# A change to a kernel

A Trainium2 kernel in raw Bass. Each change is traced through the code before it is run; then its result is given, and at the end why.

## The inputs

From the reference program:

~~~python
kernel_name = 'mk_flamingo_gated_d1_seqx_r2_6e1307'
~~~

The reference program's inputs, by name, type and shape:

~~~text
x: float32 [4, 1024, 2048]
ctx_4096: float32 [4, 64, 2048]
g_xattn: float32 [1]
g_ffn: float32 [1]
L0_xattn_Wq: float32 [2048, 2048]
L0_xattn_bq: float32 [2048]
L0_xattn_Wk: float32 [2048, 2048]
L0_xattn_bk: float32 [2048]
L0_ffn_Wq: float32 [64, 2048]
L0_ffn_Wr: float32 [48, 64]
L0_ffn_aux_keys: float32 [512, 64]
L0_ffn_aux_values: float32 [512, 2048]
L0_ffn_Wvd: float32 [128, 2048]
L0_ffn_Wvu: float32 [2048, 128]
L0_ffn_Wu1: float32 [512, 2048]
L0_ffn_bu1: float32 [512]
L0_ffn_Wu2: float32 [1, 512]
L0_ffn_bu2: float32 [1]
L0_ffn_gate_w1: float32 []
L0_ffn_gate_bias: float32 []
L0_ffn_log_rel: float32 [512]
~~~

## The kernel

This version passes the check below. Parts that the changes do not touch are left out, as marked.

~~~python
from contextlib import ExitStack
import concourse.bass as bass
from concourse import mybir
P = 128
D = 2048
KC = D // P
BATCH, SEQ, NCTX = 4, 1024, 64
TILES = BATCH * SEQ // P
PAIRS = TILES // 2
CR = BATCH * NCTX
HU = 512
BOT, RDIM, NSLOT, VB, TOPK = 64, 48, 512, 128, 8
QN = 512
# ... lines 14 to 18 left out
QC = 2 * NCTX
BW = QC + BOT + UA
CWN = NCTX + BOT + HU
# ... lines 22 to 34 left out
def f32(ap):
    return ap.bitcast(F32)
def past(engine, sem, n):
    if not (isinstance(n, int) and n <= 0):
        engine.wait_ge(sem, n)
def split_product(pe, out, left, right, start, stop, skip=False):
    (lh, ll), (rh, rl) = left, right
    pe.matmul(out, lh, rh, start=start, stop=False, skip_group_check=skip)
    pe.matmul(out, lh, rl, start=False, stop=False, skip_group_check=skip)
    return pe.matmul(out, ll, rh, start=False, stop=stop, skip_group_check=skip)
def at(t, i):
    return t[:, bass.ds(i, 1), :].rearrange("p o n -> p (o n)")
class Memory:
# ... lines 48 to 51 left out
    def ps(self, name, shape=(P, QN), dt=F32):
        return self.ctx.enter_context(self.nc.psum_tensor(f"{self.tag}_{name}", list(shape), dt))
    def sem(self, name):
        return self.ctx.enter_context(self.nc.semaphore(f"{self.tag}_{name}"))
def transpose_group(pe, bank, src, g, ident, rows=P, spread=False):
    for k in range(4):
        c = 4 * g + k
        part = slice(c, D, KC) if spread else slice(c * P, (c + 1) * P)
        ins = pe.transpose(bank[:, k * rows:(k + 1) * rows], src[0:rows, part], ident[0:rows, 0:rows])
    return ins
def keys_block(nc, io, scr, keep):
    with ExitStack() as ctx:
# ... lines 64 to 74 left out
        bank = [m.ps(f"bank{i}") for i in range(GROUPS)]
        kp = [m.ps(f"keys{u}") for u in range(2)]
        ps_small = m.ps("small")
        ps_row, ps_mu, ps_bias = ps_small[:, 0:CR], ps_small[:, CR:2 * CR], ps_small[:, 0:2 * KC]
        quarters_in, rest_in = m.sem("quarters_in"), m.sem("rest_in")
        small_in, ident_zero, ident_done = m.sem("small_in"), m.sem("ident_zero"), m.sem("ident_done")
        diag_done, mu_ready, bias_turned = m.sem("diag_done"), m.sem("mu_ready"), m.sem("bias_turned")
        gates_ready, next_hi = m.sem("gates_ready"), m.sem("next_hi")
        rows_in = [m.sem(f"rows_in{u}") for u in range(2)]
        wq_summed, wq_mean = m.sem("wq_summed"), m.sem("wq_mean")
        turned, hi_done, lo_done = m.sem("turned"), m.sem("hi_done"), m.sem("lo_done")
        product, biased, key_hi = m.sem("product"), m.sem("biased"), m.sem("key_hi")
        dot_done, row_done = m.sem("dot_done"), m.sem("row_done")
# ... lines 88 to 93 left out
        def _(sp):
            for g in range(GROUPS):
                sp.dma_start(crow[0][:, g * QN:(g + 1) * QN],
                             io["ctx"][0:P, g * QN:(g + 1) * QN]).then_inc(quarters_in, 16)
# ... lines 98 to 106 left out
            with sp.Fori(1, KC // 2) as j:
                for u in range(2):
                    sp.wait_ge(turned, C + GROUPS * (2 * j + u - 1))
                    load(sp, 2 * j + u, u)
            load_wq(sp, io, keep, 0)
            for u in range(2):
                sp.wait_ge(turned, C + GROUPS * (KC + u - 1))
# ... lines 114 to 122 left out
        def _(pe):
            pe.wait_ge(ident_done, 2)
            for n in range(C):
# ... lines 126 to 131 left out
                transpose_group(pe, bank[n % GROUPS], crow[n // GROUPS], n % GROUPS, ident,
                                spread=True).then_inc(turned, 1)
            for g in range(GROUPS):
# ... lines 135 to 137 left out
                transpose_group(pe, bank[g], rows[0], g, ident, spread=True).then_inc(turned, 1)
            pe.wait_ge(small_in, 16 * 7)
            pe.transpose(ps_bias[:, 0:2 * KC], raw[:], ident[0:2 * KC, 0:2 * KC]).then_inc(bias_turned, 1)
            def body(j, first=False, last=False):
                for u in range(2):
# ... lines 143 to 145 left out
                    for g in range(GROUPS):
                        pe.wait_ge(lo_done, C + GROUPS * n + g + 1)
                        for c in range(4 * g, 4 * g + 4):
                            ins = split_product(pe, kp[u][:, 0:CR], (T[u][0][:, c, :], T[u][1][:, c, :]),
# ... lines 150 to 156 left out
                        transpose_group(pe, bank[g], rows[1 - u], g, ident, spread=True).then_inc(turned, 1)
# ... lines 158 to 171 left out
        def _(act):
            def parts_hi(n, u):
                for g in range(GROUPS):
                    act.wait_ge(turned, C + GROUPS * n + g + 1)
                    act.activation(T[u][0][:, 4 * g:4 * g + 4, :],
                                   bank[g][:].rearrange("p (k n) -> p k n", k=4),
                                   ACT.Copy).then_inc(hi_done, 1)
            def key_parts(n, u):
                act.wait_ge(biased, n + 1)
                act.activation(KT[0][:, bass.ds(n, 1), :].rearrange("p o n -> p (o n)"), kf[u][:],
                               ACT.Copy).then_inc(key_hi, 1)
# ... lines 183 to 191 left out
            for n in range(C):
                act.wait_ge(turned, n + 1)
                act.activation(ctx_part(n, 0), bank[n % GROUPS][:].rearrange("p (k n) -> p k n", k=4),
                               ACT.Copy).then_inc(hi_done, 1)
# ... lines 196 to 203 left out
        def _(dve):
# ... lines 205 to 210 left out
            def key_parts(n, u):
                dve.wait_ge(product, n + 1)
                dve.tensor_scalar(kf[u][:], kp[u][:, 0:CR], bias[:, bass.ds(n, 1)], None,
                                  ALU.add).then_inc(biased, 1)
                dve.drain()
                dve.scalar_tensor_tensor(dot[:], kf[u][:], bias[:, bass.ds(KC + n, 1)], dot[:],
                                         ALU.mult, ALU.add).then_inc(dot_done, 1)
                dve.wait_ge(key_hi, n + 1)
                hi = f32(KT[0][:, bass.ds(n, 1), :]).rearrange("p o n -> p (o n)")
                dve.tensor_tensor(KT[1][:, bass.ds(n, 1), :].rearrange("p o n -> p (o n)"), kf[u][:], hi,
# ... lines 221 to 239 left out
            for r in range(2):
                for k in range(4):
                    dve.bn_stats(stats[r][:, k, :], crow[r][:, k * QN:(k + 1) * QN])
# ... lines 243 to 262 left out
def wq_sum(act, keep, n):
    rows = keep["rows"][wq_slot(n)]
    act.wait_ge(keep["wq_in"][n % WQ_RING], 16 * (n // WQ_RING + 1))
    return act.activation(rows[:], rows[:], ACT.Copy, accum_out=keep["wq_sum"][:, n:n + 1])
# ... lines 267 to 271 left out
def wq_low(dve, keep, n):
    hi, lo = (t[:].rearrange("p c x -> p (c x)") for t in keep["T"][n % 2])
    return dve.scalar_tensor_tensor(lo, keep["rows"][wq_slot(n)][:], keep["wq_nmean"][:, n:n + 1], f32(hi),
                                    ALU.add, ALU.subtract)
def score_weights_block(nc, io, scr, keep):
    with ExitStack() as ctx:
# ... lines 278 to 281 left out
        shifted, summed, cent_hi, cent_lo = m.sem("shifted"), m.sem("summed"), m.sem("cent_hi"), m.sem("cent_lo")
        bank = [m.ps(f"mt{i}") for i in range(KC // 2)]
        row_summed, row_mean = m.sem("row_summed"), m.sem("row_mean")
        hi_done, lo_done, used, product = m.sem("hi_done"), m.sem("lo_done"), m.sem("used"), m.sem("product")
        out_hi, out_lo = m.sem("out_hi"), m.sem("out_lo")
        block = ctx.enter_context(nc.Block())
        HALVES = [slice(h * KC // 2, (h + 1) * KC // 2) for h in range(2)]
# ... lines 289 to 304 left out
        def _(pool):
# ... lines 306 to 308 left out
            pool.tensor_tensor(cent, cent, f32(ctxT[1][:]), ALU.add).then_inc(summed, 1)
# ... lines 310 to 315 left out
        def _(act):
# ... lines 317 to 324 left out
            for n in range(1, KC):
# ... lines 326 to 328 left out
                if n == 6:
                    act.wait_ge(summed, 1)
                if n in (6, 7):
                    act.activation(ctxT[0][:, HALVES[n - 6], :], cent[:, HALVES[n - 6], :],
                                   ACT.Copy).then_inc(cent_hi, 1)
            for b in range(KC // 2):
                act.wait_ge(product, b + 1)
                act.activation(out[0][:, 2 * b:2 * b + 2, :], bank[b][:].rearrange("p (c n) -> p c n", c=2),
                               ACT.Copy).then_inc(out_hi, 1)
# ... lines 338 to 359 left out
        def _(pe):
            def step(n, u, first=False, last=False):
                hi, lo = T[u]
                if not first:
                    pe.wait_ge(lo_done, n)
                for c in range(KC):
                    ins = split_product(pe, bank[c // 2][:, (c % 2) * CR:(c % 2 + 1) * CR],
                                        (hi[:, c, :], lo[:, c, :]),
# ... lines 368 to 395 left out
def ffn_block(nc, io, scr, keep):
    with ExitStack() as ctx:
# ... lines 398 to 411 left out
        bank = [m.ps(f"bank{i}") for i in range(GROUPS)]
        ps_av, ps_small, ps_rk, ps_g = m.ps("av"), m.ps("small"), m.ps("rk"), m.ps("g")
        rows_in = keep["ffn_in"]
        small_in, late_in, wvu_stored = m.sem("small_in"), m.sem("late_in"), m.sem("wvu_stored")
        turned, hi_done, lo_done = m.sem("turned"), m.sem("hi_done"), m.sem("lo_done")
        product, av_out, av_turned, av_kept = m.sem("product"), m.sem("av_out"), m.sem("av_turned"), m.sem("av_kept")
        keys_turned, keys_out, wr_turned, wr_out = (m.sem("keys_turned"), m.sem("keys_out"),
                                                    m.sem("wr_turned"), m.sem("wr_out"))
        wr2_done, ak2_done = m.sem("wr2_done"), m.sem("ak2_done")
        rk_ready, rk_out, g_ready = m.sem("rk_ready"), m.sem("rk_out"), m.sem("g_ready")
        slot_f32, slot_hi = m.sem("slot_f32"), m.sem("slot_hi")
        rs1, rs2, q2s = keep["rs1"], keep["rs2"], keep["q2s"]
        row_sum, row_nmean = m.sb("row_sum", [P, 1]), m.sb("row_nmean", [P, 1])
        centred = m.sem("centred")
# ... lines 426 to 434 left out
        def _(sp):
            sp.dma_start(wr[:], io["Wr"]).then_inc(small_in, 16)
            sp.dma_start(ak[:], io["aux_keys"].rearrange("(t p) b -> p t b", p=P)).then_inc(small_in, 16)
            for half in range(2):
                sp.dma_start(logr[BOT:BOT + 2, half * NSLOT:(half + 1) * NSLOT],
                             io["log_rel"].rearrange("(a n) -> a n", a=1).broadcast_to([2, NSLOT])
                             ).then_inc(small_in, 16)
            for n in range(FFN_RING, len(jobs)):
                sp.wait_ge(turned, GROUPS * (n - FFN_RING + 1))
# ... lines 444 to 448 left out
            sp.dma_start(scr["wvu"], wvuT.rearrange("p c n -> p (c n)")).then_inc(wvu_stored, 16)
            for u, load in ((2, load_blocks), (3, load_rows)):
                last = max(n for n in range(len(jobs)) if ffn_buffer(n) == u)
                sp.wait_ge(turned, GROUPS * (last + 1))
# ... lines 453 to 455 left out
        def _(pe):
# ... lines 457 to 463 left out
            for n, (r, _) in enumerate(jobs):
# ... lines 465 to 468 left out
                for g in range(GROUPS):
                    if n:
                        pe.wait_ge(lo_done, GROUPS * (n - 1) + g + 1)
                    transpose_group(pe, bank[g], rows[ffn_buffer(n)], g, ident, r,
                                    n in CENTRED_JOBS).then_inc(turned, 1)
                if n in PRODUCTS:
                    pe.wait_ge(lo_done, GROUPS * n)
                    for c in range(KC):
                        ins = split_product(pe, ps_av[:, 0:2 * P], (wvd[0][:, c, :], wvd[1][:, c, :]),
# ... lines 478 to 502 left out
        def _(act):
            def centre(n):
                own, r = rows[ffn_buffer(n)], jobs[n][0]
                act.wait_ge(rows_in[ffn_buffer(n)], 16 * (n // FFN_RING + 1))
                act.activation(own[0:r, :], own[0:r, :], ACT.Copy, accum_out=row_sum[0:r, :])
                act.drain()
                act.activation(row_nmean[0:r, :], row_sum[0:r, :], ACT.Copy, scale=-1.0 / D)
# ... lines 510 to 512 left out
            for n, (r, dst) in enumerate(jobs):
# ... lines 514 to 523 left out
                for g in range(GROUPS):
                    act.wait_ge(turned, GROUPS * n + g + 1)
                    act.activation(dst[0][:, 4 * g:4 * g + 4, :],
                                   bank[g][:, 0:4 * r].rearrange("p (k n) -> p k n", k=4),
                                   ACT.Copy).then_inc(hi_done, 1)
                if n == 2:
                    act.wait_ge(small_in, 16 * 4)
                    act.activation(wr2[:, 0:BOT], wr[:], ACT.Copy)
                    act.activation(wr2[:, BOT:2 * BOT], wr[:], ACT.Copy).then_inc(wr2_done, 1)
                    act.activation(ak2[:, :, 0:BOT], ak[:], ACT.Copy, scale=0.125)
                    act.activation(ak2[:, :, BOT:2 * BOT], ak[:], ACT.Copy, scale=0.125).then_inc(ak2_done, 1)
                if n == 7:
                    act.wait_ge(slot_f32, 2)
                    act.activation(rs1[:, 0:NSLOT], gate2, ACT.Copy)
                    act.activation(rs1[:, NSLOT:2 * NSLOT], akT8, ACT.Copy)
                    act.activation(rs2[BOT:BOT + 2, :], logr[BOT:BOT + 2, :], ACT.Copy).then_inc(slot_hi, 1)
        @block.vector
        def _(dve):
            dve.memset(q2s[BOT:BOT + 2, :].bitcast(F32), 1.0)
            for n, (r, dst) in enumerate(jobs):
                if n == CENTRED_JOBS[0]:
                    dve.wait_ge(keep["mt_out"], MT_STORED)
                for g in range(GROUPS):
                    turned_group = bank[g][:, 0:4 * r].rearrange("p (k n) -> p k n", k=4)
                    if n == WVU:
                        dve.wait_ge(turned, GROUPS * n + g + 1)
# ... lines 550 to 587 left out
def load_blocks(sp, io, keep, t):
    view = io["x"].rearrange("(t k j) (q f) -> t q j k f", k=P // LANES, j=LANES, q=QUADS)
    for q in range(QUADS):
        sp.dma_start(keep["blocks"][q * LANES:(q + 1) * LANES, :].rearrange("j (k f) -> j k f", f=QN),
# ... lines 592 to 595 left out
def join_batch_b(sp, scr, done, part, k):
    sp.dma_start(scr["b"][part, :, :, :, k, :],
                 scr[("mt", "cent")[k]][part].rearrange("(p c) (b n) -> p c b n", c=KC, n=NCTX)).then_inc(done, 16)
def load_joined_b(sp, scr, keep, b):
    for part in range(2):
        sp.dma_start(f32(keep["bw"][part][:, :, 0:2 * NCTX]),
                     scr["b"][part, :, :, bass.ds(b, 1), :, :].rearrange("p c o k n -> p c (o k n)")
                     ).then_inc(keep["b_in"], 16)
def load_ctx(sp, scr, keep, b):
    for half in range(2):
        sp.dma_start(f32(keep["ctx_out"][1][half * NCTX:(half + 1) * NCTX, b % 2, :]),
                     scr["ctx"][b * NCTX:(b + 1) * NCTX, :]).then_inc(keep["ctx_in"][b % 2], 16)
def context_high(act, keep, done, b):
    hi, raw = keep["ctx_out"]
    act.wait_ge(keep["ctx_in"][b % 2], 32 * (b // 2 + 1))
    act.activation(hi[:, b % 2, :], f32(raw[:, b % 2, :]), ACT.Copy).then_inc(done, 1)
def context_low(engine, keep, high_done, done, b):
    hi, raw = keep["ctx_out"]
    engine.wait_ge(high_done, b + 1)
    engine.tensor_tensor(raw[:, b % 2, :], f32(raw[:, b % 2, :]), f32(hi[:, b % 2, :]),
                         ALU.subtract).then_inc(done, 1)
def load_batch_b(sp, scr, keep, b):
    for part in range(2):
        for k, name in enumerate(("mt", "cent")):
            sp.dma_start(f32(keep["bw"][part][:, :, k * NCTX:(k + 1) * NCTX]),
                         scr[name][part].rearrange("(p c) n -> p c n", c=KC)[:, :, bass.ds(b * NCTX, NCTX)]
                         ).then_inc(keep["b_in"], 16)
def token_block(nc, io, scr, keep):
    with ExitStack() as ctx:
# ... lines 625 to 628 left out
        xT = [tuple(z[:, i * D:(i + 1) * D].rearrange("p (c n) -> p c n", n=P) for i in range(2)) for z in keep["Z"]]
# ... lines 630 to 640 left out
        neg_s, e1, junk, junk2 = (rest[:, 3 * P + k * NCTX:3 * P + (k + 1) * NCTX] for k in range(4))
# ... lines 642 to 651 left out
        bank = [m.ps(f"bank{i}") for i in range(2)]
        psA, psB = m.ps("hidden_sum"), [m.ps(f"b_sum{u}") for u in range(2)]
        psR, psS, psM = m.ps("router"), m.ps("slots"), m.ps("small")
        cT, tgx = keep["ctxT"], keep["tgx"]
        gram_ps, wide_ps = [psR, psM], [psS, psB[1]]
        spare_z = keep["z"][:].rearrange("p t v -> p (t v)")[:, TILES * VB - 4 * CWN:TILES * VB]
# ... lines 658 to 660 left out
        S = {n: m.sem(n) for n in (
            "cw_product", "cw_padded", "cw_scaled", "cw_high", "cw_low", "cw_stored", "cw_in", "joined", "turned", "x_hi",
# ... lines 663 to 670 left out
        v = {n: hw[:, k * TILES:(k + 1) * TILES] for k, n in enumerate(names)}
        total, rowsum, half_bu2 = (hw[:, len(names) * TILES + k:len(names) * TILES + k + 1] for k in range(3))
# ... lines 673 to 676 left out
        def load_batch_cw(sp, b):
            for half in range(2):
                sp.dma_start(f32(cw1[half * NCTX:(half + 1) * NCTX, :]),
                             scr["cw"][0, bass.ds(b * NCTX, NCTX), :]).then_inc(S["cw_in"], 16)
            sp.dma_start(f32(cw2[0:NCTX, :]), scr["cw"][1, bass.ds(b * NCTX, NCTX), :]).then_inc(S["cw_in"], 16)
        def load_tile(sp, t):
            sp.wait_ge(S["turned"], G * t)
# ... lines 684 to 687 left out
        def _(sp):
# ... lines 689 to 713 left out
            sp.wait_ge(S["turned"], G * TILES)
            load_x(sp, io, keep["out_rows"], keep["out_x_in"], 0, 0)
            sp.wait_ge(S["squares"], TILES)
            load_x(sp, io, keep["out_rows"], keep["out_x_in"], 1, 1)
            sp.wait_ge(S["c_sum"], TILES)
            sp.wait_ge(keep["ctx_stored"], 16)
            load_ctx(sp, scr, keep, 0)
            sp.dma_start(f32(keep["wvu_out"][1]), scr["wvu"]).then_inc(keep["wvu_in"], 16)
# ... lines 722 to 725 left out
        def _(pe):
            def b_part(t, u, g):
                pe.wait_ge(S["x_lo"], G * t + g + 1)
                for c in range(4 * g, 4 * g + 4):
                    ins = split_product(pe, psB[u][:, 0:BW], (xT[u][0][:, c, :], xT[u][1][:, c, :]),
                                        (bw[0][:, c, :], bw[1][:, c, :]), c == 0, c == KC - 1, True)
                return ins
            def a_part(t, u, g, first):
                if g == 0 and not first:
                    pe.wait_ge(S["hidden"], t)
                for c in range(4 * g, 4 * g + 4):
                    split_product(pe, psA[:, 0:UB], (xT[u][0][:, c, :], xT[u][1][:, c, :]),
# ... lines 738 to 763 left out
            def tile(t, u, late=True, late_z_too=True, first=False, second=False, j=None):
# ... lines 765 to 791 left out
                for out, n0, n1 in ((psB[u][:, NCTX:BW], 0, CWN - UB), (psA[:, 0:UB], CWN - UB, CWN)):
# ... lines 793 to 798 left out
            def context_products(r):
                for c in range(KC):
                    left = tuple(cT[i][:, c, r * P:(r + 1) * P] for i in range(2))
                    split_product(pe, gram_ps[r][:, 0:P], left, left, c == 0, c == KC - 1, True)
                    split_product(pe, gram_ps[r][:, P:P + BOT + UA], left,
                                  (bw[0][:, c, QC:BW], bw[1][:, c, QC:BW]), False, c == KC - 1, True)
                    ins = split_product(pe, wide_ps[r][:, 0:UB], left, (wu[0][:, c, :], wu[1][:, c, :]), c == 0,
# ... lines 806 to 817 left out
            late_turn_w(TILES - 2)
            late_query(TILES - 1)
            late_z(TILES - 2)
            late_route(TILES - 1)
            late_turn_w(TILES - 1)
            late_z(TILES - 1, last=True)
# ... lines 824 to 826 left out
        def _(act):
            def x_hi(t, u, g):
                act.wait_ge(S["turned"], G * t + g + 1)
                act.activation(xT[u][0][:, 4 * g:4 * g + 4, :], bank[g % 2][:].rearrange("p (k n) -> p k n", k=4),
                               ACT.Copy).then_inc(S["x_hi"], 1)
# ... lines 832 to 838 left out
            def late_q_hi(t):
                act.wait_ge(S["q_turned"], t + 1)
                past(act, S["routed"], t)
                act.activation(qS[:], q_turned_ps, ACT.Copy)
                act.activation(q2s[0:BOT, :], q_turned_ps[0:BOT, :], ACT.Copy).then_inc(S["q_hi"], 1)
            def att_hi(t):
                act.wait_ge(S["att_turned"], t + 1)
                act.activation(attS[:], att_turned_ps, ACT.Copy).then_inc(S["att_hi"], 1)
# ... lines 847 to 849 left out
            def late_w_out(t):
                act.wait_ge(S["w_turned"], t + 1)
                past(act, S["z_sum"], t)
                act.activation(wT, psR[:], ACT.Copy).then_inc(S["w_out"], 1)
# ... lines 854 to 856 left out
            def row_sum(t, u):
                act.wait_ge(keep["plain_in"], 16 * t + 16)
                act.activation(plain[:], plain[:], ACT.Copy, accum_out=rsum[u][:]).then_inc(S["row_sum"], 1)
# ... lines 860 to 885 left out
            def context_hi(r):
                act.wait_ge(S["cw_scaled"], r + 1)
                act.activation(cw_hi[r], cw[r], ACT.Copy).then_inc(S["cw_high"], 1)
# ... lines 889 to 902 left out
            tile(TILES - 2, 0)
            tile(TILES - 1, 1, last=True)
            t = TILES - 1
# ... lines 906 to 917 left out
            act.activation(keep["wvu_out"][0], f32(keep["wvu_out"][1]), ACT.Copy).then_inc(keep["wvu_hi"], 1)
# ... lines 919 to 921 left out
        def _(pool):
            def power(out, in_, tmp):
                pool.tensor_tensor(tmp, in_, keep["eps"][:], ALU.add)
# ... lines 925 to 948 left out
            def keep_att(t, u):
                pool.wait_ge(S["att"], t + 1)
                pool.tensor_copy(keep["att"][:, bass.ds(t, 1), :].rearrange("p o n -> p (o n)"),
                                 att2[u][:, 0:NCTX]).then_inc(S["kept_att"], 1)
# ... lines 953 to 956 left out
            pool.memset(f32(cw2[NCTX:P, :]), 0.0).then_inc(S["cw_padded"], 1)
# ... lines 958 to 979 left out
            tile(TILES - 2, 0)
            tile(TILES - 1, 1, last=True)
            late(TILES - 1, 1)
            late_keep(TILES - 1, 1)
        @block.vector
        def _(dve):
            def turn_x(t, g):
                dve.transpose(bank[g % 2][:].rearrange("p (c k j) -> p c k j", c=4, j=LANES),
                              blocks[:].rearrange("p (k i c) -> p c k i", k=P // LANES, c=KC)[:, 4 * g:4 * g + 4]
                              ).then_inc(S["turned"], 1)
# ... lines 990 to 995 left out
            def soft_scores(t, u, batch):
# ... lines 997 to 1001 left out
                dve.scalar_tensor_tensor(neg_s, psB[u][:, 0:NCTX], nscale[:, 0:1], at(keep["bq_rows"], batch),
# ... lines 1003 to 1005 left out
            def soft_att(t, u, first):
# ... lines 1007 to 1011 left out
                dve.tensor_scalar(att2[u][:, 0:NCTX], e1, einv[:, 0:1], None, ALU.mult)
                dve.tensor_scalar(att2[u][:, NCTX:2 * NCTX], e1, einv[:, 0:1], None,
                                  ALU.mult).then_inc(S["att"], 1)
            def att_lo(t):
                dve.wait_ge(S["att_hi"], t + 1)
                dve.tensor_tensor(attS[NCTX:P, :], att_turned_ps[NCTX:P, :], f32(attS[NCTX:P, :]),
                                  ALU.subtract).then_inc(S["att_lo"], 1)
            def late_stats(t, u, batch, first):
# ... lines 1020 to 1022 left out
                dve.tensor_tensor_reduce(junk, psB[u][:, NCTX:2 * NCTX], att2[u][:, 0:NCTX],
                                         keep["cov_scale"][:, 0:1], mvk[u][:, 1:2],
                                         ALU.mult, ALU.add, st2[u][:, 1:2]).then_inc(S["var1"], 1)
                dve.scalar_tensor_tensor(junk2, att2[u][:, 0:NCTX], 1.0, at(keep["mu_scaled"], batch),
                                         ALU.mult, ALU.mult, accum_out=shift[:])
                dve.drain()
                dve.tensor_tensor(st2[u][:, 0:1], shift[:], mvk[u][:, 0:1], ALU.add)
            def late_scale(t, u):
# ... lines 1031 to 1034 left out
                dve.scalar_tensor_tensor(hid[:, 0:UA], psB[u][:, QC + BOT:BW], st2[u][:, 2:3], keep["bu1"][:, 0:UA],
                                         ALU.mult, ALU.add)
                dve.scalar_tensor_tensor(hid[:, UA:HU], psA[:, 0:UB], st2[u][:, 2:3], keep["bu1"][:, UA:HU], ALU.mult,
                                         ALU.add).then_inc(S["hidden"], 1)
# ... lines 1039 to 1042 left out
            def late_poly(t):
                dve.wait_ge(S["square"], t + 1)
                dve.tensor_scalar(act1, act1, 0.044715, 1.0, ALU.mult, ALU.add).then_inc(S["poly"], 1)
            def late_slots(t):
# ... lines 1047 to 1054 left out
                dve.tensor_tensor_reduce(ws, psS[:], picked, 1.0, -3.0e38, ALU.add, ALU.max, wmax[:])
                dve.drain()
                dve.tensor_scalar(wneg[:], wmax[:], -1.0, None, ALU.mult).then_inc(S["slots"], 1)
            def late_learned(t, u):
                dve.wait_ge(S["tanh"], t + 1)
                dve.wait_ge(S["hw"], t + 1)
                dve.scalar_tensor_tensor(act1, act1, 1.0, hw, ALU.add, ALU.mult,
# ... lines 1062 to 1069 left out
            def gates():
# ... lines 1071 to 1074 left out
                dve.wait_ge(S["kept_stats"], TILES + 1)
                dve.tensor_scalar(half_bu2, keep["bu2"][:], 0.5, None, ALU.mult).then_inc(S["half_bias"], 1)
                op(dve.tensor_scalar, v["ve"], var, EPS, None, ALU.add)
                op(dve.reciprocal, v["ve"], v["ve"])
                op(dve.tensor_tensor, v["ratio"], v["ve"], var, ALU.mult)
                dve.tensor_scalar(v["one_plus"], v["ratio"], 1.0, None, ALU.add).then_inc(S["ready"], 1)
# ... lines 1081 to 1084 left out
                op(dve.tensor_tensor, v["dist"], v["dist"], v["flat"], ALU.add)
# ... lines 1086 to 1088 left out
                op(dve.tensor_tensor, v["log"], v["log"], v["flat"], ALU.add)
                op(dve.tensor_tensor, v["log"], v["log"], v["ratio"], ALU.mult)
                dve.tensor_reduce(rowsum, v["log"], AX.X, ALU.add).then_inc(S["log_summed"], 1)
                dve.wait_ge(S["all_summed"], 1)
                op(dve.tensor_scalar, total, ps_total[:, 0:1], 1.0 / (TILES * P), 1.0e-6, ALU.mult, ALU.add)
# ... lines 1094 to 1096 left out
                op(dve.tensor_scalar, v["u"], v["th"], 1.25, 1.25, ALU.mult, ALU.add)
                op(dve.tensor_tensor, v["u"], v["u"], v["log"], ALU.add)
                op(dve.tensor_scalar, v["u"], v["u"], 0.0, 5.0, ALU.max, ALU.min)
                op(dve.tensor_scalar, v["u"], v["u"], -TAU_LOW, 1.0 / (TAU_HIGH - TAU_LOW), ALU.add, ALU.mult)
                op(dve.tensor_scalar, v["u"], v["u"], 0.0, 1.0, ALU.max, ALU.min)
                dve.tensor_scalar(v["u"], v["u"], keep["w1"][:, 0:1], keep["gb"][:, 0:1], ALU.mult,
                                  ALU.add).then_inc(S["squashed"], 1)
# ... lines 1104 to 1107 left out
                op(dve.tensor_scalar, v["gate"], v["gate"], 0.5, 0.5, ALU.mult, ALU.add)
# ... lines 1109 to 1112 left out
                op(dve.tensor_scalar, keep["f_x"][:], v["u"], 1.0, None, ALU.add)
# ... lines 1114 to 1128 left out
                    x_lo(t + 1, 1 - u, 0)
                    x_lo(t + 1, 1 - u, 1)
                soft_scores(t, u, j // 4)
                if first:
                    turn_ready(t + 1)
                    turn_x(t + 1, 0)
                    turn_x(t + 1, 1)
                elif not last:
                    turn_x(t + 1, 2)
                soft_att(t, u, first or second)
                if late_z_too:
                    late_z(t - 2)
                if first:
                    x_lo(t + 1, 1 - u, 0)
                    x_lo(t + 1, 1 - u, 1)
                    dve.drain()
                    turn_x(t + 1, 2)
                if not last:
                    turn_x(t + 1, 3)
                if late:
                    late_slots(t - 1)
                if not last:
                    x_lo(t + 1, 1 - u, 2)
                    x_lo(t + 1, 1 - u, 3)
                att_lo(t)
                if late:
                    late_learned(t - 1, 1 - u)
            def context_scale(r):
                dve.wait_ge(S["cw_product"], r + 1)
                dve.tensor_scalar(cw[r][:, CWN - UB:CWN], wide_ps[r][:, 0:UB], tgx[:, 0:1], None, ALU.mult)
                dve.tensor_scalar(cw[r][:, NCTX:CWN - UB], gram_ps[r][:, P:P + BOT + UA], tgx[:, 0:1], None,
                                  ALU.mult)
                for k in range(2):
                    own = slice(k * NCTX, (k + 1) * NCTX)
                    ins = dve.tensor_scalar(cw[r][own, 0:NCTX], gram_ps[r][own, own], tgx[own, 0:1], 0.5,
                                            ALU.mult, ALU.mult)
                ins.then_inc(S["cw_scaled"], 1)
            def context_lo(r):
                dve.wait_ge(S["cw_high"], r + 1)
                dve.tensor_tensor(cw_lo[r], cw[r], f32(cw_hi[r]), ALU.subtract).then_inc(S["cw_low"], 1)
            dve.tensor_scalar(keep["cov_scale"][:], keep["tgx"][:], 2.0 / D, None, ALU.mult)
            context_scale(0)
            turn_ready(0)
            turn_x(0, 0)
            turn_x(0, 1)
            context_lo(0)
            dve.wait_ge(S["cw_product"], 2)
            for g in range(G):
                x_lo(0, 0, g)
                if g < 2:
                    dve.drain()
                    turn_x(0, g + 2)
            context_scale(1)
            context_lo(1)
            tile(0, 0, 0, late=False, late_z_too=False, first=True)
            tile(1, 1, 0, late_z_too=False, second=True)
            for u in range(2):
                tile(2 + u, u, 1)
            with dve.Fori(2, PAIRS - 1) as j:
                for u in range(2):
                    tile(2 * j + u, u, j)
            tile(TILES - 2, 0, PAIRS - 1)
            tile(TILES - 1, 1, PAIRS - 1, last=True)
            t, u = TILES - 1, 1
            late_stats(t, u, BATCH - 1, False)
            late_scale(t, u)
            late_q_lo(t)
            late_poly(t)
            late_z(t - 1)
            late_slots(t)
            late_learned(t, u)
            gates()
            late_z(t)
def output_block(nc, io, scr, keep):
    with ExitStack() as ctx:
        m = Memory(nc, ctx, "ob")
        ident = keep["ident"]
        (ctx1, ctx2), wvu = keep["ctx_out"], keep["wvu_out"]
        RING = OUT_RING
        x = keep["out_x"]
# ... lines 1209 to 1216 stand in the diff
        block = ctx.enter_context(nc.Block())
        xout = io["out"].rearrange("(t p) d -> t p d", p=P)
        PER_BATCH = TILES // BATCH
        @block.sync
        def _(sp):
            for s in (RING - 2, RING - 1):
                load_x(sp, io, x, x_in, s, s)
            for t in range(RING, TILES):
                b, k = divmod(t, PER_BATCH)
                if k == PER_BATCH - 1 and b + 1 < BATCH:
                    sp.wait_ge(S["summed"], 4 * PER_BATCH * b)
                    load_ctx(sp, scr, keep, b + 1)
                sp.wait_ge(stored[t % RING], 16 * (t // RING))
                load_x(sp, io, x, x_in, t, t % RING)
        @block.tensor
        def _(pe):
            def turn(t, u):
# ... lines 1234 to 1261 stand in the diff
                act.activation(x[s][:], x[s][:], ACT.Identity, bias=keep["f_0"][:, t:t + 1],
                               scale=keep["f_x"][:, t:t + 1]).then_inc(S["affine"], 1)
            def store(t, s):
                act.wait_ge(S["added"], 4 * t + 4)
                act.dma_start(xout[t], x[s][:]).then_inc(stored[s], 16)
            hi(0, 0)
            affine(0, 0)
            for t in range(TILES):
                if t + 1 < TILES:
                    hi(t + 1, (t + 1) % 2)
                    affine(t + 1, (t + 1) % RING)
                store(t, t % RING)
                b, k = divmod(t, PER_BATCH)
                if k == 4 and b + 1 < BATCH:
                    context_high(act, keep, keep["ctx_hi"], b + 1)
            for s in range(RING):
                act.wait_ge(stored[s], 16 * (TILES // RING))
        @block.vector
        def _(dve):
            def scale(t, u):
                f_att, f_z = keep["f_att"][:, t:t + 1], keep["f_z"][:, t:t + 1]
                for half in range(2):
                    dve.tensor_scalar(az[u][:, half * NCTX:(half + 1) * NCTX], keep["att"][:, t, :], f_att, None,
                                      ALU.mult)
# ... lines 1286 to 1292 stand in the diff
            def add(t, s, n):
                dve.wait_ge(S["summed"], 4 * t + n + 1)
# ... lines 1295 to 1301 stand in the diff
                s, u, ahead = t % RING, t % 2, t + 1 < TILES
                if ahead:
                    scale(t + 1, 1 - u)
                add(t, s, 0)
                add(t, s, 1)
                if ahead:
                    lo(t + 1, 1 - u)
                add(t, s, 2)
                add(t, s, 3)
                b, k = divmod(t, PER_BATCH)
                if k == 5 and b + 1 < BATCH:
                    context_low(dve, keep, keep["ctx_hi"], keep["ctx_lo"], b + 1)
def gated_cross_attention_and_memory(nc, io):
    scr = {
        "mt": nc.dram_tensor("scratch_mt", [2, D, CR], F32).ap(),
        "cent": nc.dram_tensor("scratch_centred", [2, D, CR], F32).ap(),
        "b": nc.dram_tensor("scratch_b", [2, P, KC, BATCH, 2, NCTX], F32).ap(),
        "cw": nc.dram_tensor("scratch_cw", [2, CR, CWN], F32).ap(),
        "ctx": nc.dram_tensor("scratch_ctx", [CR, D], F32).ap(),
        "wvu": nc.dram_tensor("scratch_wvu", [P, D], F32).ap(),
    }
    with ExitStack() as outer:
        m = Memory(nc, outer, "k")
        keep = {
            "ident": m.sb("ident", [P, P]), "ones": m.sb("ones", [P, P]),
            "mu_all": m.sb("mu_all", [P, CR]), "mu_scaled": m.sb("mu_scaled", [P, BATCH, NCTX]),
            "bq_rows": m.sb("bq_rows", [P, BATCH, NCTX]), "bias_cols": m.sb("bias_cols", [P, 2 * KC]),
            "stats": m.sb("stats", [P, TILES, 4]),
            "att": m.sb("att", [P, TILES, NCTX]), "z": m.sb("z", [P, TILES, VB]),
            "rows": [m.sb(f"rows{u}", [P, D]) for u in range(FFN_RING)],
            "Z": [m.sb(f"turned{i}", [P, KC * CR], F32R) for i in range(2)],
        }
        way_out = m.sb("way_out", [P, 2 * CWN], F32R)
        keep["out_rows"] = keep["rows"][2:] + keep["rows"][:2]
        keep["blocks"], keep["plain"] = keep["rows"][2:]
        keep["cw_hi"] = [way_out[:, r * CWN:(r + 1) * CWN] for r in range(2)]
        keep["ctxT"] = [z[:].rearrange("p (c n) -> p c n", n=CR) for z in keep["Z"]]
        for n in ("tgx", "tgf", "w1", "gb", "bu2", "minus_half", "inv_d", "eps", "cov_scale"):
            keep[n] = m.sb(n, [P, 1])
        for n in ("f_x", "f_0", "f_att", "f_z"):
            keep[n] = m.sb(n, [P, TILES])
        for n in ("ctx_hi", "ctx_lo", "ctx_stored", "cent_out", "b_in", "wvu_in", "wvu_hi", "wvu_lo",
                  "mt_out", "blocks_in", "plain_in"):
            keep[n] = m.sem(n)
        for n, count in (("wq_in", WQ_RING), ("ffn_in", FFN_RING), ("ctx_in", 2),
                         ("out_x_in", OUT_RING)):
            keep[n] = [m.sem(f"{n}{i}") for i in range(count)]
        with ExitStack() as first:
            m = Memory(nc, first, "a")
            keep["cent"] = m.sb("cent", [P, KC, CR], F32R)
            keep["KT"] = [m.sb("KT0", [P, KC, CR], F32R)]
            keep["T"] = [[m.sb("T00", [P, KC, P], F32R)], []]
            m.sb("filler", [P, KC * (BW + UB) - 2 * KC * CR - KC * P])
            keep["mt_low"] = m.sb("mt_low", [P, KC, CR], F32R)
            keep["KT"].append(m.sb("KT1", [P, KC, CR], F32R))
            keep["T"][0].append(m.sb("T01", [P, KC, P], F32R))
            keep["T"][1] += [m.sb(f"T1{i}", [P, KC, P], F32R) for i in range(2)]
            keep["wq_sum"], keep["wq_nmean"] = m.sb("wq_sum", [P, KC]), m.sb("wq_nmean", [P, KC])
            keys_block(nc, io, scr, keep)
            score_weights_block(nc, io, scr, keep)
        with ExitStack() as second:
            own = keep["out_rows"] if "out_rows" in keep else keep["rows"]
            with ExitStack() as late:
                m, slots = Memory(nc, late, "late"), []
                for i in range(2):
                    m.sb(f"below{i}", [P, 3 * D])
                    slots += [m.sb(f"x{2 * i + k}", [P, D]) for k in range(2)]
                    m.sb(f"above{i}", [P, KC * (BW + UB) - 5 * D])
            keep["out_x"] = own[:2] + slots + own[2:]
            m = Memory(nc, second, "b")
            W = keep["weights"] = [m.sb(f"weights{i}", [P, KC * (BW + UB)], F32R) for i in range(2)]
            keep["bw"] = [w[:, 0:KC * BW].rearrange("p (c n) -> p c n", n=BW) for w in W]
            keep["wu"] = [w[:, KC * BW:KC * (BW + UB)].rearrange("p (c n) -> p c n", n=UB) for w in W]
            keep["ctx_out"] = [w[:, 0:2 * D].rearrange("p (b d) -> p b d", d=D) for w in W]
            keep["wvu_out"] = [w[:, 2 * D:3 * D] for w in W]
            with ExitStack() as third:
                m = Memory(nc, third, "c")
                keep["rs1"] = m.sb("slots_hi", [P, 2 * NSLOT], F32R)
                keep["rs2"] = m.sb("slots_lo", [BOT + 2, 2 * NSLOT], F32R)
                keep["q2s"] = m.sb("query_ones", [BOT + 2, P], F32R)
# ... lines 1382 to 1411 left out
~~~

## The check

Each version is built for the chip and then run in the instruction-level simulator with its race detector on. The run must end, and the outputs must be finite and agree with the reference within bounds. A version can fail by a data race, a semaphore race, a deadlock, NaN or inf, wrong values, a read of memory that it has not written, or a refusal by the build. The simulator fills memory that was never written with NaN and refuses most reads of bytes that still belong to an earlier tile. The race detector takes semaphore waits and drains, with what follows from them, as order. Queue order serves between TensorE's matmuls and transposes, except in the row-tile case below; on another engine it does not order a compute instruction's write after an earlier compute instruction's read, whatever the distance. It also counts as data races, when nothing orders them, two engines on one PSUM bank and 32-partition quadrant, reads included; two matmuls from different row tiles of one tiling mode into one bank and quadrant; and two Pool instructions in which different Q7 cores both read or both write the same 16 partitions, the cores being counted from each operand's start partition. A wait on an engine's compute instruction covers its earlier compute instructions. Most reads of SBUF or PSUM bytes last written under another tensor's name are refused, padding included.

## Change 1, to the kernel above

~~~diff
--- before.py
+++ after.py
@@ -1209,8 +1209,9 @@
         az = [m.sb(f"att_z{u}", [P, 2 * P]) for u in range(2)]
         azT = [keep["Z"][u][:, 0:2 * P] for u in range(2)]
         zl = [keep["Z"][u][:, 2 * P:3 * P] for u in range(2)]
+        stack = [keep["Z"][u][:, 3 * P:4 * P] for u in range(2)]
         turn_ps = [m.ps(f"turned{u}") for u in range(2)]
-        po = [m.ps(f"out{n}") for n in range(4)]
+        po = [[m.ps(f"out{q}{k}") for k in range(2)] for q in range(3)]
         x_in = keep["out_x_in"]
         stored = [m.sem(f"stored{s}") for s in range(RING)]
         S = {n: m.sem(n) for n in ("scaled", "turned", "hi", "lo", "affine", "summed", "added")}
@@ -1234,28 +1235,34 @@
                 pe.wait_ge(S["scaled"], t + 1)
                 pe.transpose(turn_ps[u][:, 0:P], az[u][:, 0:P], ident[:])
                 pe.transpose(turn_ps[u][:, P:2 * P], az[u][:, P:2 * P], ident[:]).then_inc(S["turned"], 1)
-            def chunk(t, u, n, b):
-                if t > 0:
-                    pe.wait_ge(S["added"], 4 * t + n - 3)
-                cols = slice(n * QN, (n + 1) * QN)
-                pe.matmul(po[n][:], azT[u][:, 0:P], ctx1[:, b % 2, cols], start=True, stop=False)
-                pe.matmul(po[n][:], azT[u][:, 0:P], ctx2[:, b % 2, cols], start=False, stop=False)
-                split_product(pe, po[n][:], (azT[u][:, P:2 * P], zl[u]), (wvu[0][:, cols], wvu[1][:, cols]),
-                              False, True).then_inc(S["summed"], 1)
+            def pair(t, u, h, b):
+                q = 2 * t + h
+                if q >= 3:
+                    pe.wait_ge(S["added"], 2 * q - 4)
+                out = po[q % 3]
+                cols = [slice((2 * h + k) * QN, (2 * h + k + 1) * QN) for k in range(2)]
+                for k in range(2):
+                    half = slice(k * NCTX, (k + 1) * NCTX)
+                    pe.matmul(out[k][:], azT[u][half, 0:P], ctx2[half, b % 2, cols[k]], start=True, stop=False)
+                for k in range(2):
+                    pe.matmul(out[k][:], stack[u], ctx1[:, b % 2, cols[k]], start=False, stop=False)
+                    split_product(pe, out[k][:], (azT[u][:, P:2 * P], zl[u]),
+                                  (wvu[0][:, cols[k]], wvu[1][:, cols[k]]), False, True).then_inc(S["summed"], 1)
             pe.wait_ge(keep["wvu_lo"], 1)
             turn(0, 0)
             for t in range(TILES):
                 u, b = t % 2, t // PER_BATCH
                 pe.wait_ge(S["lo"], t + 1)
                 pe.wait_ge(keep["ctx_lo"], b + 1)
-                for n in range(4):
-                    chunk(t, u, n, b)
-                    if n == 1 and t + 1 < TILES:
+                for h in range(2):
+                    pair(t, u, h, b)
+                    if h == 0 and t + 1 < TILES:
                         turn(t + 1, 1 - u)
         @block.scalar
         def _(act):
             def hi(t, u):
                 act.wait_ge(S["turned"], t + 1)
+                act.activation(stack[u][0:NCTX, :], turn_ps[u][0:NCTX, 0:P], ACT.Copy)
                 act.activation(azT[u], turn_ps[u][:, 0:2 * P], ACT.Copy).then_inc(S["hi"], 1)
             def affine(t, s):
                 act.wait_ge(x_in[s], 16 * (t // RING) + 16)
@@ -1286,7 +1293,7 @@
                 dve.tensor_scalar(az[u][:, P:2 * P], keep["z"][:, t, :], f_z, None, ALU.mult).then_inc(S["scaled"], 1)
             def lo(t, u):
                 dve.wait_ge(S["hi"], t + 1)
-                dve.tensor_tensor(azT[u][NCTX:P, 0:P], turn_ps[u][NCTX:P, 0:P], f32(azT[u][NCTX:P, 0:P]),
+                dve.tensor_tensor(stack[u][NCTX:P, :], turn_ps[u][NCTX:P, 0:P], f32(azT[u][NCTX:P, 0:P]),
                                   ALU.subtract)
                 dve.tensor_tensor(zl[u], turn_ps[u][:, P:2 * P], f32(azT[u][:, P:2 * P]),
                                   ALU.subtract).then_inc(S["lo"], 1)
@@ -1295,7 +1302,8 @@
                 if n == 0:
                     dve.wait_ge(S["affine"], t + 1)
                 cols = slice(n * QN, (n + 1) * QN)
-                dve.tensor_tensor(x[s][:, cols], x[s][:, cols], po[n][:], ALU.add).then_inc(S["added"], 1)
+                dve.tensor_tensor(x[s][:, cols], x[s][:, cols], po[(2 * t + n // 2) % 3][n % 2][:],
+                                  ALU.add).then_inc(S["added"], 1)
             scale(0, 0)
             lo(0, 0)
             for t in range(TILES):
~~~

### Trace

1. The diff, hunk by hunk.
- Hunk 1: adds `stack[u]`, columns 3P:4P of `keep["Z"][u]`. `po` goes from four PSUM tensors to three sets of two.
- Hunk 2, PE: `chunk` becomes `pair`, with q = 2t + h, bank set q % 3 and an `added` wait of 2q - 4. The `ctx2` product of each k becomes one K=64 matmul over its own half. The `ctx1` product reads `stack[u]`. The loop runs over h.
- Hunk 2, ACT: `hi` gains a copy into `stack[u][0:NCTX]`.
- Hunk 3, DVE: `lo` writes rows 64:128 of `stack[u]` instead of `azT[u]`.
- Hunk 4, DVE: `add` reads `po[(2 * t + n // 2) % 3][n % 2]`.

2. Space and names. `turn_ps` has 2 banks and `po` has 6, each [128, 512] fp32, or 2 KiB. The total is 8 banks, and the Trainium skill's PSUM page gives 8 per partition. No PSUM tensor is printed as held in `keep`, and `token_block` itself opens 2 + 1 + 2 + 3 = 8, so nothing from an outer scope takes a bank. The names `out00` to `out21` are distinct. `Z` is KC*CR = 4096 columns wide, and `stack` takes 384:512, clear of `azT` (0:256) and `zl` (256:384). The `x` slots come from `keep["rows"]` and the late slots laid over the weights, not from `Z`. SBUF does not grow.

3. Is the arithmetic still the split product? `scale` writes the same att*f_att into both 64-column halves of `az`, so after the transpose rows 0:64 and 64:128 of `turn_ps` hold the same values. `load_ctx` writes the same 64 context rows into both halves of `ctx_out[1]`. `context_high` and `context_low` make `ctx1` the high part and `ctx2` the low part, in both halves. Now `azT[:, 0:P]` is high in all 128 rows. `azT[half] x ctx2[half]` gives att_hi*ctx_lo for either half. `stack` has att_hi in rows 0:64 and att_lo in rows 64:128, so `stack x ctx1` gives (att_hi + att_lo)*ctx_hi. Only att_lo*ctx_lo is gone, the term that `split_product` also omits. The z part keeps its three products. The values agree.

4. Are all bytes of `stack[u]` written before use? Rows 0:64 come from the new ACT copy, through `turn_ps[u][0:NCTX, 0:P]`. Rows 64:128 come from DVE. ACT's `S["hi"]` increment is on the second activation and covers the first. DVE waits `hi >= t+1`, then increments `lo` on its second instruction, which covers its write to `stack`. PE waits `lo >= t+1`. Both writers are therefore before the read, one of them through `hi`. The name is that of `Z` in each case. The DVE rows 64:128 are disjoint from ACT's rows 0:64, so no write meets another.

5. Does the ACT write to `stack[u]` overtake PE's reads from tile t-2? `hi(t)` waits `turned >= t+1`, incremented by `turn(t)`. PE issues `turn(t)` after `pair(t-1, ., 0)`, hence after both pairs of t-2. For t=2: order is pair(0,0), turn(1), pair(0,1), pair(1,0), turn(2). `turned >= 3` covers pair(0,1), the last reader of `stack[0]` and `azT[0]`. The DVE write follows through `hi`. Closed for t=31 by the same order: pair(29,1) precedes turn(31).

6. Can `azT[u]` or `turn_ps[u]` be overwritten under DVE's `lo(t)`? `turn(t+2)` waits `scaled >= t+3`. DVE issues `scale(t+2)` in trip t+1, after `lo(t)` of trip t-1, so the increment covers it. ACT's `hi(t+2)` follows `turned >= t+3`. ACT reads `turn_ps[u]` twice and DVE reads it only after `hi`, so the two engines are never on that bank together. The bank is closed.

7. `az` rewrite: `scale(t+1)` writes `az[1-u]`, last read by `turn(t-1)`. DVE passed `hi >= t` in `lo(t-1)`, which needed `turned >= t`. This is ordered.

8. PSUM ring counts. Pair q reuses the banks of q-3. The adds of pair p bring `added` to 2p + 2, so for p = q-3 that is 2q-4, the number waited on.
- q=0,1,2: fresh sets 0,1,2, no wait.
- q=3 (t=1, h=1): set 0, waits 2, the adds n=0,1 of t=0.
- q=4 (t=2, h=0): set 1, waits 4, the whole of t=0.
- q=33 (t=16, h=1): set 0, waits 62; pair 30 is t=15, h=0, and its adds end at 4*15 + 2 = 62.
- q=63: set 0, waits 122; pair 60 ends at 122.

DVE's index for t=1: n=0,1 give set 2, n=2,3 give set 3 % 3 = 0. PE has q=2 and q=3 there. They match.

9. `summed` counts. Each k increments once, so out[k] of pair q is signalled at 2q + k + 1 = 4t + n + 1, DVE's wait. After `summed` for k=0, PE still writes out[1], but that is another bank. Its next writes go to other sets until the `added` wait. No PE/DVE meeting in a bank.

10. Deadlock? In trip t, PE's pair(t,0) needs `added >= 4t-4`, all of t-2. turn(t+1) needs `scaled >= t+2`, issued by DVE at the start of trip t after the adds of t-1, which need pairs already issued. DVE's adds 0,1 need pair(t,0), issued before that turn. `lo(t+1)` needs turn(t+1) and ACT `hi(t+1)`. ACT issues that before `store(t)`, while `affine(t+1)` waits only for loads. pair(t,1) needs `added >= 4t-2`, from trip t-1. Adds 2,3 follow. At t=31 there is no ahead work. No cycle appears.

11. Context buffers. SP reloads buffer (b+1) % 2 after `summed >= 4*PER_BATCH*b`, the final increment of batch b-1. In `pair` the increment for k=1 is last, after all `ctx1` and `ctx2` reads. For b=1 that is 32, pair 15's last. Unchanged in meaning. PE's `ctx_lo >= b+1` stands ahead of each tile, so both K=64 reads are after the low write.

12. Row tiles. The K=64 matmuls take operands that both start at partition 0 or both at 64, with outputs at partition 0; those are legal tile rows. Do two different row tiles of one mode meet in one bank? k=0 is rows 0:64 into out[0], and k=1 is rows 64:128 into out[1]. In every set, out[0] sees only half 0 and out[1] only half 1. The skill's PSUM page names different row tiles of one tiling mode in one bank as the collision, so separate banks satisfy it. The following `stack` matmul uses the full 128 rows, a different mode, and shares the rows of both tiles. The check's rule does not name that pair, and queue order serves otherwise.

13. Accumulation flags. The K=64 matmul with `start=True` writes 128 partitions x 512 columns, clearing and setting the whole bank in all four quadrants. Later matmuls add with `start=False`, and `split_product` ends with stop True. Interleaved groups are in separate banks, so neither start clears the other.

14. Operands. `stack` and `azT` are F32R slices; the DVE subtraction has one PSUM input and one SBUF input, both at partition 64, as does its output. ACT writes SBUF from PSUM. These engines may reach these memories.

15. Weighing. No fault was met. The riskiest new access is the pair of K=64 matmuls, followed by full-row accumulation in the same banks. It closes on `pe.matmul(out[k][:], azT[u][half, 0:P], ctx2[half, b % 2, cols[k]], ...)`, where k fixes both the half and the bank. The ring closes on `pe.wait_ge(S["added"], 2 * q - 4)`. A small doubt remains over how the detector treats a half-row tile followed by a full one. The forecast is a pass.

Verdict before the run: it passes the check (chance of passing: 87 in 100).

### Result

The version passed the check. It also gave the right result on a Trainium2 chip.

## Why change 1 passed

A near version failed with a data race:

~~~text
PsumBankConflict: PSUM bank conflict (core 0): DVE READ(ob_turned0) and the earlier Activation READ(ob_turned0) both use PSUM bank 0, partitions 0-31, and nothing orders them: the earlier instruction is Activation instruction #651 and engine DVE is only synchronized with Activation instructions through #650.
Prior Instruction I-5804 : ACT Activation out=[dt.float32r@k_turned0_set+384:[[4096, 64], [1, 128]]] in=[dt.float32@ob_turned0_set:[[512, 64], [1, 128]], 0, 1, 0] func=ActivationFunctionType.Copy  update:S[ob_stacked]++1
[cut]
~~~

From that version to this one:

~~~diff
--- before.py
+++ after.py
@@ -1215,5 +1215,5 @@
         x_in = keep["out_x_in"]
         stored = [m.sem(f"stored{s}") for s in range(RING)]
-        S = {n: m.sem(n) for n in ("scaled", "turned", "hi", "stacked", "lo", "affine", "summed", "added")}
+        S = {n: m.sem(n) for n in ("scaled", "turned", "hi", "lo", "affine", "summed", "added")}
         block = ctx.enter_context(nc.Block())
         xout = io["out"].rearrange("(t p) d -> t p d", p=P)
@@ -1254,5 +1254,4 @@
                 u, b = t % 2, t // PER_BATCH
                 pe.wait_ge(S["lo"], t + 1)
-                pe.wait_ge(S["stacked"], t + 1)
                 pe.wait_ge(keep["ctx_lo"], b + 1)
                 for h in range(2):
@@ -1264,6 +1263,6 @@
             def hi(t, u):
                 act.wait_ge(S["turned"], t + 1)
+                act.activation(stack[u][0:NCTX, :], turn_ps[u][0:NCTX, 0:P], ACT.Copy)
                 act.activation(azT[u], turn_ps[u][:, 0:2 * P], ACT.Copy).then_inc(S["hi"], 1)
-                act.activation(stack[u][0:NCTX, :], turn_ps[u][0:NCTX, 0:P], ACT.Copy).then_inc(S["stacked"], 1)
             def affine(t, s):
                 act.wait_ge(x_in[s], 16 * (t // RING) + 16)
~~~

The easiest place to break was the second ACT read of `turn_ps[u]`. In this version `hi` issues the `stack` copy first, and `act.activation(azT[u], turn_ps[u][:, 0:2 * P], ACT.Copy).then_inc(S["hi"], 1)` comes last. A wait on an engine's compute instruction covers its earlier compute instructions, so DVE's `dve.wait_ge(S["hi"], t + 1)` in `lo` covers both reads.

The near version put the `stack` copy after the `hi` increment and signalled it with `stacked`, on which only PE waited. The message shows this: Activation #651 updates `ob_stacked`, and DVE is synchronized only through #650, likely the `azT` copy. Partitions 0-31 point to DVE's `zl` subtraction as the likely partner, since the other subtraction reads rows 64:128 only. Both engines only read, yet the check counts reads in one bank and quadrant as a race. The Trainium skill's PSUM page agrees: a ScalarE read with a VectorE read there raises `PSUM_COLLISION` and mostly returns wrong data. The near version on a chip: not run.

Elsewhere, `pe.wait_ge(S["added"], 2 * q - 4)` guards the three-set ring, and k keeps each row half in its own bank.

The trace in hindsight. The forecast was right. Step 6 decided the point that the near version failed on: "ACT reads `turn_ps[u]` twice and DVE reads it only after `hi`". It holds because both reads stand at or before that increment, an order step 4 states for the increment. Step 8's ring recounts: pair q-3 ends its adds at 2q-4, giving 62 for q=33 and 122 for q=63. Step 15 ranked the K=64 matmuls as riskiest and left a doubt about a half-row tile followed by full rows in one bank. The check accepted that sequence, and the chip run gave the right result with it.

To carry over. When a second ScalarE read of a PSUM bank is added beside a VectorE reader, check that the semaphore VectorE waits on is incremented by the last ScalarE read, or by a later ScalarE compute instruction or drain, even though neither engine writes the bank.
